# A change to a kernel

A Trainium2 kernel in raw Bass. Each change is traced through the code before it is run; then its result is given, and at the end why.

## The kernel

This version passes the check below. Parts that the changes do not touch are left out, as marked.

~~~python
import concourse.bass as bass
from concourse import mybir
from contextlib import ExitStack
F32 = mybir.dt.float32
I32 = mybir.dt.int32
BF16 = mybir.dt.bfloat16
F16 = mybir.dt.float16
ALU = mybir.AluOpType
ACT = mybir.ActivationFunctionType
AX_X = mybir.AxisListType.X
D = 128
MUL = 32
TILE = 128
TPC = 4
CH = TILE * TPC
LN_EPS = 1e-5
# ... lines 17 to 23 left out
PROJ, ROW2, ROW2_P, ROW2_X, ROW2_D = D + 16, 272, 8, 136, 264
class Chunk:
    def __init__(self, i, slot, turn, ring):
        self.i, self.slot, self.turn, self.ring = i, slot, turn, ring
    def has(self, back):
        return not isinstance(self.i, int) or self.i >= back
    def count(self, back=0):
        return self.i + (1 - back)
    def slot_used(self):
        return not isinstance(self.turn, int) or self.turn > 0
    def landed(self, amount, back=0):
        return (self.turn + (1 - back)) * amount
def run_chunks(eng, n, ring, lags, body, base=0):
    deep = max(lags)
    before = base // ring
# ... lines 39 to 52 left out
def hold(eng, w):
    eng.sem_inc(w["held"], 1)
class Phase:
    def __init__(self, nc, ctx, tag):
        self.nc, self.ctx, self.tag, self.taken = nc, ctx, tag, []
    def sb(self, name, shape, dt=F32):
        return self.ctx.enter_context(self.nc.sbuf_tensor(f"{self.tag}_{name}", shape, dt))
    def ps(self, name, shape=(128, 512), dt=F32):
        return self.ctx.enter_context(self.nc.psum_tensor(f"{self.tag}_{name}", list(shape), dt))
    def sem(self, name):
        s = self.nc.alloc_semaphore(f"{self.tag}_{name}")
        self.taken.append(s)
        return s
    def sems(self, name, n):
        return [self.sem(f"{name}{k}") for k in range(n)]
# ... lines 68 to 71 left out
def tiles(t):
    return t.rearrange("p (t c) -> p t c", t=TPC)
def ln_stats(nc, y, stats, mv, tiles_of=range(TPC), at=0):
    for t in tiles_of:
        nc.vector.bn_stats(stats[:, at + t, :], y[:, t, :])
def ln_aggregate(nc, stats, mv, n):
    last = None
    for t in range(n):
        last = nc.vector.bn_aggr(mv[:, t, :], stats[:, t, :])
    return last
def ln_rstd(nc, act, mv, rstd, eps):
    nc.scalar.activation(rstd, mv, ACT.Ln, bias=eps[:, 0:1])
    act.drain()
    return nc.scalar.activation(rstd, rstd, ACT.Exp, scale=-0.5)
def ln_twice_rstd(nc, act, var, rstd, w):
    nc.scalar.activation(rstd[:, 0, :], var, ACT.Ln, bias=w["eps"][:, 0:1])
    nc.scalar.activation(rstd[:, 1, :], var, ACT.Ln, bias=w["eps2"][:, 0:1], scale=1.0 + LN_EPS)
    act.drain()
    return nc.scalar.activation(rstd[:, :, :], rstd[:, :, :], ACT.Exp, scale=-0.5)
def ln_apply(nc, out, y, mv, rstd):
    last = None
    for t in range(TPC):
        last = nc.vector.tensor_scalar(out[:, t, :], y[:, t, :], mv[:, t, 0:1], rstd[:, t:t + 1],
                                       ALU.subtract, ALU.mult)
    return last
def transpose4(nc, out, rows, ident):
    last = None
    for t in range(TPC):
        last = nc.tensor.transpose(out[:, t * TILE:(t + 1) * TILE], rows[:, t, :], ident[:, :])
    return last
def spread(nc, out, cols, ident):
    last = None
    for t in range(TPC):
        last = nc.tensor.matmul(out[:, t * TILE:(t + 1) * TILE], cols[:, t:t + 1].to_broadcast([128, 128]),
                                ident[:, :], start=True, stop=True)
# ... lines 107 to 109 left out
def build_constants(nc, P, g, A):
# ... lines 111 to 136 left out
    with ExitStack() as ctx:
        Q = Phase(nc, ctx, "prep")
# ... lines 139 to 146 left out
        bias = Q.sb("bias", [3, 2, TPC, D])
# ... lines 148 to 153 left out
        zeroed, made, loaded, transposed, turned, combined, centred, flipped = (
            Q.sem(n) for n in ("zeroed", "made", "loaded", "transposed", "turned", "combined", "centred", "flipped"))
# ... lines 156 to 169 left out
                def load(dst, src):
                    sp.dma_start(dst, src, allow_slow_non_contiguous=True).then_inc(loaded, 16)
                    n_loads[0] += 1
# ... lines 173 to 320 left out
def build_isolated(nc, g, w, T, A):
    N = g.N
# ... lines 323 to 325 left out
    with ExitStack() as ctx:
        P = Phase(nc, ctx, "iso")
        R = 4
        x_in = P.sb("x_in", [128, R, TPC, D])
        xT, x2T = P.sb("xT", [128, 2, CH]), P.sb("x2T", [128, 2, CH])
        x1 = P.sb("x1", [128, R, TPC, D])
        row2 = P.sb("row2", [128, R, TPC, ROW2])
# ... lines 333 to 335 left out
        stats, mv = P.sb("stats", [128, 4, 6]), P.sb("mv", [128, TPC, 2])
        square = P.sb("square", [128, TPC])
        rstd = P.sb("rstd", [128, 2, TPC])
        shift = P.sb("shift", [128, TPC])
        ps_xT, ps_x2T = P.ps("ps_xT"), P.ps("ps_x2T")
# ... lines 341 to 354 stand in the diff
            return part.rearrange("(p t) c -> p t c", t=TPC)
        def pair(ps):
            return ps[:, :].rearrange("p (t c) -> p t c", t=TPC)
        def steps(cs):
            return next(c.i + k + 1 for c, k in zip(cs, LAGS) if c is not None)
        with nc.Block() as block:
            @block.sync
            def _(sp):
                def step(cs):
                    t0, x1c, w2 = cs
                    if t0 is not None:
                        if t0.has(R):
                            sp.wait_ge(pe_["xT"], t0.count(R))
                        sp.dma_start(x_in[:, t0.slot], rows(T.x, t0)).then_inc(x_loaded[t0.slot], 16)
                    def store(c, name, table, tile, sem):
                        sp.wait_ge(sem, c.count())
                        if isinstance(c.i, int) and c.i == n - 1:
                            sp.wait_ge(stored[name][(n - 2) % R], 16 * turns(n - 1, (n - 2) % R, R))
                        sp.dma_start(rows(table, c), tile).then_inc(stored[name][c.slot], 16)
                    if x1c is not None:
# ... lines 375 to 384 stand in the diff
            def _(pool):
                nc.gpsimd.memset(square[:, :], 1.0)
                nc.gpsimd.memset(rstd[:, :, :], 1.0)
                nc.gpsimd.memset(mv[:, :, :], 1.0)
                pool.drain()
# ... lines 390 to 419 stand in the diff
                def step(cs):
                    t0, z1, _, t2, w2 = cs
# ... lines 422 to 447 left out
            def _(act):
# ... lines 449 to 451 left out
                def step(cs):
                    t0, z1, _, t2, w2 = cs
# ... lines 454 to 458 left out
                    if w2 is not None:
                        act.wait_ge(pe_["w"], w2.count())
                        keep_projection(nc, row2[:, w2.slot], pair(ps_w)).then_inc(ac_["row"], 1)
                    if t2 is not None:
# ... lines 463 to 469 stand in the diff
                        last.then_inc(ac_["x2"], 1)
# ... lines 471 to 481 left out
                    act.wait_ge(ve_["stats"], steps(cs))
# ... lines 483 to 488 left out
            def _(dve):
                v = nc.vector
                dve.wait_ge(made, 1)
                def step(cs):
                    _, _, x1c, t2, _ = cs
# ... lines 494 to 525 left out
def project(nc, out, xT, w):
    for t in range(TPC):
        nc.tensor.matmul(out[:, t, 0:PROJ], xT[:, t * TILE:(t + 1) * TILE], w["W2x"][:, :], start=True, stop=False)
        last = nc.tensor.matmul(out[:, t, ROW2_P:ROW2_X], w["ones3"][:, :], w["bias2"][:, 0:D], start=False, stop=True)
    return last
# ... lines 531 to 533 left out
class Sizes:
    def __init__(self, N, E):
        self.N, self.E = N, E
        self.NQ = -(-N // 128)
        self.LE = 125
        self.GT = 4
        self.TT = E // self.LE
        assert E % self.LE == 0 and self.TT % (2 * self.GT) == 0
        self.ED = -(-E // CH) * CH
        self.EC = -(-2 * E // CH) * CH
class Tables:
    pass
def build_sort(nc, g, w, T, A):
    N, E, NQ, LE, GT, TT = g.N, g.E, g.NQ, g.LE, g.GT, g.TT
    GE = GT * LE
# ... lines 549 to 557 stand in the diff
        quot = P.sb("quot", [LE, 2 * TT])
# ... lines 559 to 561 left out
        earlier = P.sb("earlier", [LE, LE])
        below = P.sb("below", [128, 128])
# ... lines 564 to 570 stand in the diff
        oh_lane = P.sb("oh_lane", [LE, 4, 128], BF16)
        oh_quot = P.sb("oh_quot", [LE, 4, NQ], BF16)
        key_row = P.sb("key_row", [128, 2, GE], I32)
# ... lines 574 to 580 left out
        at_d = P.sb("at_d", [LE, 2, GT], I32)
        out_c = P.sb("out_c", [LE, 2, GT, 2], I32)
        out_d = P.sb("out_d", [LE, 2, GT, REC], I32)
# ... lines 584 to 590 stand in the diff
            P.sem(s) for s in ("oh_ready", "updated", "run_copied", "looked", "selected"))
        row_ready, row_used, rec_ready = P.sem("row_ready"), P.sem("row_used"), P.sem("rec_ready")
        keys_landed, attrs_landed, scattered = (P.sems(s, 2) for s in ("keys_landed", "attrs_landed", "scattered"))
        padded = P.sem("padded")
        A_keys = [A["dst"], A["src"]]
        def col(t, c):
            return t[:, c.i:c.i + 1] if isinstance(c.i, int) else t[:, bass.ds(c.i, 1)]
        def group(c):
            s = c.slot // GT
            return Chunk(c.turn * 2 + s, s, c.turn, 2)
        def seg(t, start, size):
            return t[start:start + size] if isinstance(start, int) else t[bass.ds(start, size)]
# ... lines 603 to 615 stand in the diff
                    n_pads += 1
                    at = 1 + used
# ... lines 618 to 622 left out
                def step(cs):
                    c = cs[0]
                    k = step.k
                    first = c.i - k * (TT // GT)
                    if not isinstance(first, int):
                        first = sp.snap(first)
# ... lines 629 to 633 left out
                    if k == 0:
# ... lines 635 to 637 left out
                        for lo, hi, name in ((W_SH, W_SH + N_SH, "edge_attr_4"), (W_LEN, W_LEN + N_LEN, "edge_attr_10")):
                            src = seg(A[name], start, GE)
# ... lines 640 to 666 left out
                def step(cs):
                    c = cs[0]
                    pool.wait_ge(rec_ready, c.count())
                    hold(pool, w)
                    for t in range(GT):
                        pool.indirect_dma_start(T.rec_c, bass.IndirectOffsetOnAxis(ap=at_c[:, c.slot, t:t + 1], axis=0),
                                                out_c[:, c.slot, t, :], None, bounds_check=bound_c, oob_is_err=False)\
                            .then_inc(scattered[c.slot], 16)
                        if step.k == 0:
                            pool.indirect_dma_start(T.rec_d, bass.IndirectOffsetOnAxis(ap=at_d[:, c.slot, t:t + 1], axis=0),
                                                    out_d[:, c.slot, t, :], None, bounds_check=bound_d, oob_is_err=False)\
                                .then_inc(scattered[c.slot], 16)
# ... lines 679 to 686 left out
                    def step(cs):
                        c = cs[0]
                        pe.wait_ge(oh1, c.count())
                        nc.tensor.matmul(ps_look[k][0][:, 0:NQ], oh_lane[:, c.slot % 4, :], oh_quot[:, c.slot % 4, :],
                                         start=isinstance(c.i, int) and c.i == k * TT,
                                         stop=isinstance(c.i, int) and c.i == k * TT + TT - 1).then_inc(hist_done, 1)
# ... lines 693 to 716 left out
            def _(act):
# ... lines 718 to 720 left out
                def step(cs):
                    c = cs[0]
                    if isinstance(c.i, int) and c.i == 2 * TT - 1:
                        return
                    act.wait_ge(updated, c.i + 2)
                    if c.has(1):
                        act.wait_ge(looked, c.count(1))
                    nc.scalar.activation(running[:, (c.slot + 1) % 2, :], ps_run[:, 0:NQ], ACT.Copy).then_inc(run_copied, 1)
                run_chunks(act, 2 * TT, RING, [0], step)
            @block.vector
# ... lines 731 to 737 stand in the diff
                dve.drain()
                v.tensor_copy(lane[:, :], part[:, :])
# ... lines 740 to 748 left out
                def step(cs):
                    if cs[0].has(4):
                        dve.wait_ge(hist_done, cs[0].count(4))
                    one_hots(cs[0], cs[0].slot % 4, oh1)
# ... lines 753 to 763 left out
                dve.drain()
# ... lines 765 to 771 stand in the diff
                        dve.drain()
# ... lines 773 to 797 left out
                        for i in range(2 if k == 0 else 1):
                            first = rank[:, c.slot % 2:c.slot % 2 + 1] if i == 0 else 0.0
# ... lines 800 to 834 left out
    RING = 8
    def __init__(self, P, nc, g, w, table, width, n, backwards):
        self.nc, self.g, self.w, self.table, self.width, self.n, self.back = nc, g, w, table, width, n, backwards
        R = self.RING
        self.rec = P.sb("rec", [128, R, TPC, width], I32)
        self.near = P.sb("near", [128, R, 2, TPC], I32)
        self.same = P.sb("same", [128, R, 2, TPC], BF16)
        self.inner = P.sb("inner", [128, R, TPC])
        self.row = P.sb("row", [128, R, TPC])
        self.to = P.sb("to", [128, R, TPC], I32)
        self.of = P.sb("of", [128, R, 2, TPC], I32)
        self.landed = P.sems("rec_landed", R)
        self.ready = P.sem("idx_ready")
# ... lines 848 to 852 left out
    def rows(self, t, start, off=0):
        part = t[start + off:start + off + CH] if isinstance(start, int) else t[bass.ds(start + off, CH)]
        return part
    def load(self, sp, c, start):
        R = self.rows
        with self.nc.allow_non_contiguous_dma(reason="one word per slot"):
            sp.dma_start(self.rec[:, c.slot], R(self.table, start, 1).rearrange("(t p) w -> p t w", p=128))\
              .then_inc(self.landed[c.slot], 16)
            for k in range(2):
                sp.dma_start(self.near[:, c.slot, k, :],
                             R(self.table, start, 2 * k)[:, 0].rearrange("(t p) -> p t", p=128))\
                  .then_inc(self.landed[c.slot], 16)
# ... lines 865 to 869 left out
        first, last = (1, 0) if self.back else (0, 1)
# ... lines 871 to 904 left out
    return t[:, 0:1] if S.back else t[:, CH - 1:CH]
# ... lines 906 to 982 stand in the diff
    with ExitStack() as ctx:
# ... lines 984 to 990 stand in the diff
        xsT = P.sb("xsT", [128, CH])
# ... lines 992 to 996 left out
        part = P.sb("part", [128, 3, CH])
# ... lines 998 to 1000 left out
        stats, mv = P.sb("stats", [128, 4, 6]), P.sb("mv", [128, 4, 2])
        rstd, shift = P.sb("rstd", [128, 4]), P.sb("shift", [128, 4])
        ps_w = [P.ps(f"ps{k}") for k in range(3)]
        ps_g1, ps_g2, ps_m, ps_o, ps_z = (P.ps("ps_" + k) for k in ("g1", "g2", "m", "o", "z"))
        pe_ = {k: P.sem("pe_" + k) for k in ("tr", "h", "m", "s", "g", "w", "o", "z")}
        ac_ = {k: P.sem("ac_" + k) for k in ("tr", "h", "m", "s", "rstd", "out")}
        ve_ = {k: P.sem("ve_" + k) for k in ("part", "msg", "agg", "y", "stats", "shift")}
        gathered, scattered, saved = P.sems("gathered", R), P.sems("scattered", R), P.sems("saved", R)
        with nc.Block() as block:
            @block.sync
            def _(sp):
                def step(cs):
# ... lines 1013 to 1024 left out
                    if c is not None:
                        start = S.start(sp, c)
                        sp.wait_ge(ac_["out"], c.count())
                        hold(sp, w)
# ... lines 1029 to 1035 stand in the diff
            def _(pool):
                bound = pool.to_reg(g.N - 1)
                def step(cs):
                    c = cs[0]
                    if c is not None:
                        pool.wait_ge(S.ready, c.count())
                        hold(pool, w)
                        S.gather(pool, c, 0, xs, T.x, bound, gathered)
                        S.gather(pool, c, 1, xd, T.x, bound, gathered)
                    c = cs[1]
                    if c is not None:
                        pool.wait_ge(ac_["out"], c.count())
                        hold(pool, w)
                        S.scatter(pool, c, out, T.x1, bound, scattered)
# ... lines 1050 to 1155 left out
            def _(dve):
                v = nc.vector
                def step(cs):
# ... lines 1159 to 1202 left out
                    if mix is not None:
# ... lines 1204 to 1207 left out
                        v.tensor_tensor(part[:, 2, :], ps_g2[:, :], sh[:, 0, :], ALU.mult).then_inc(ve_["part"], 1)
                    if f_y is not None:
# ... lines 1210 to 1216 stand in the diff
def apply_rows(nc, out, y, shift, rstd):
    last = None
    for t in range(TPC):
        last = nc.scalar.activation(out[:, t, :], y[:, t, :], ACT.Identity, bias=shift[:, t:t + 1],
                                    scale=rstd[:, t:t + 1])
    return last
def build_layer1(nc, g, w, T, A):
    n = g.ED // CH
    with ExitStack() as ctx:
# ... lines 1226 to 1232 stand in the diff
        x2T = P.sb("x2T", [128, 2, CH])
        xsT = P.sb("xsT", [128, CH])
# ... lines 1235 to 1241 left out
        stats, mv = P.sb("stats", [128, 4, 6]), P.sb("mv", [128, 4, 2])
        rstd, shift = P.sb("rstd", [128, 4]), P.sb("shift", [128, 4])
        ps = [P.ps(f"ps{k}") for k in range(4)]
        ps_x2T, ps_w = P.ps("ps_x2T"), P.ps("ps_w", (128, 2 * CH))
        projected = ps_w[:, :].rearrange("p (t c) -> p t c", t=TPC)
        pe_ = {k: P.sem("pe_" + k) for k in ("tr", "trd", "m", "z", "x2T", "w")}
        ac_ = {k: P.sem("ac_" + k) for k in ("tr", "trd", "m", "inv", "rstd", "out", "x2T", "row")}
        ve_ = {k: P.sem("ve_" + k) for k in ("sum", "mean", "y", "stats", "shift")}
        gathered, scattered, loaded = P.sems("gathered", R), P.sems("scattered", R), P.sems("loaded", R)
        with nc.Block() as block:
# ... lines 1252 to 1264 stand in the diff
                    hold(sp, w)
# ... lines 1266 to 1273 stand in the diff
                def step(cs):
                    c = cs[0]
                    if c is not None:
                        pool.wait_ge(S.ready, c.count())
                        hold(pool, w)
                        S.gather(pool, c, 0, xs, T.x1, bound, gathered)
                    c = cs[1]
                    if c is not None:
                        pool.wait_ge(ac_["row"], c.count())
                        hold(pool, w)
                        S.scatter(pool, c, out, T.row2, bound, scattered)
                run_chunks(pool, n, R, [0, 6], step)
                for s in range(R):
                    pool.wait_ge(scattered[s], 64 * turns(n, s, R))
            @block.tensor
            def _(pe):
# ... lines 1290 to 1300 stand in the diff
                            pe.wait_ge(ac_["tr"], a.count(1))
                        transpose4(nc, ps[0], xs[:, a.slot], w["ident"]).then_inc(pe_["tr"], 1)
                        if a.has(1):
                            pe.wait_ge(ac_["m"], a.count(1))
                        spread(nc, ps[2], S.same[:, a.slot, 0, :], w["identb"]).then_inc(pe_["m"], 1)
                        pe.wait_ge(loaded[a.slot], a.landed(16))
# ... lines 1307 to 1312 stand in the diff
                        if b.has(1):
                            pe.wait_ge(ve_["y"], b.count(1))
# ... lines 1315 to 1321 left out
                    if t2 is not None:
# ... lines 1323 to 1325 left out
                        transpose4(nc, ps_x2T, out[:, t2.slot, :, ROW2_X:ROW2_X + D], w["ident"]).then_inc(pe_["x2T"], 1)
                run_chunks(pe, n, R, [0, 1, 2, 3], step)
            @block.scalar
            def _(act):
# ... lines 1330 to 1336 stand in the diff
                            act.wait_ge(ve_["sum"], a.count(1))
                        ac(xsT[:, :], ps[0][:, :], ACT.Copy).then_inc(ac_["tr"], 1)
                        act.wait_ge(pe_["m"], a.count())
                        ac(mask[:, :], ps[2][:, :], ACT.Copy).then_inc(ac_["m"], 1)
# ... lines 1341 to 1356 left out
                    if d is not None:
                        act.wait_ge(pe_["x2T"], d.count())
                        if d.has(2):
                            act.wait_ge(pe_["w"], d.count(2))
                        ac(x2T[:, d.slot % 2, :], ps_x2T[:, :], ACT.Copy).then_inc(ac_["x2T"], 1)
# ... lines 1362 to 1383 stand in the diff
                            dve.wait_ge(ac_["out"], d.count(1))
# ... lines 1385 to 1392 stand in the diff
                        dve.wait_ge(ac_["tr"], a.count())
                        dve.wait_ge(ac_["m"], a.count())
                        scan(nc, S, degree[:, k, :], mask[:, :], ones[:, :],
                             None if first else edge_col(S, degree[:, 1 - k, :]), ALU.mult, ALU.add)
# ... lines 1397 to 1423 stand in the diff
    x34 = T.x34.rearrange("n k d -> n (k d)")
    halves = T.row2.rearrange("n (k c) -> (n k) c", k=2)
    HALF = ROW2 // 2
    IDX, SC, SEG, ROW, FIN = 0, 2, 3, 4, 5
    with ExitStack() as ctx:
        P = Phase(nc, ctx, "l2")
        S = Slots(P, nc, g, w, T.rec_c, 2, n, False)
        R = S.RING
# ... lines 1432 to 1452 left out
        stats, mv = P.sb("stats", [128, 4, 6]), P.sb("mv", [128, 4, 2])
        rstd, shift = P.sb("rstd", [128, 2, TPC]), P.sb("shift", [128, 2, TPC])
# ... lines 1455 to 1460 left out
        made = P.sem("made")
        pe_ = {k: P.sem("pe_" + k) for k in ("step", "value", "rows")}
        ac_ = {k: P.sem("ac_" + k) for k in ("spread", "exp", "share", "elu", "rstd", "out")}
        ve_ = {k: P.sem("ve_" + k) for k in ("score", "drop", "num", "top", "z", "y", "stats", "shift")}
# ... lines 1465 to 1468 left out
                def step(cs):
                    c = cs[0]
                    start = S.start(sp, c)
                    if c.slot_used():
                        sp.wait_ge(scattered[c.slot], c.landed(64, 1))
                    hold(sp, w)
                    S.load(sp, c, start)
# ... lines 1476 to 1684 left out
def build_layer3(nc, g, w, T, A):
    n = g.ED // CH
    x_rows = T.x34.rearrange("n k d -> (n k) d")
    IDX, PRE, TURN, REL, KVQ, SEG, ROW, FIN = range(8)
    with ExitStack() as ctx:
        P = Phase(nc, ctx, "l3")
        S = Slots(P, nc, g, w, T.rec_d, REC, n, False)
        R = S.RING
        xs, xd, out = (P.sb(k, [128, R, TPC, D]) for k in ("xs", "xd", "out"))
        xsT, xdT = P.sb("xsT", [128, 2, CH]), P.sb("xdT", [128, 4, CH])
        kind, dt = P.sb("kind", [128, 2, TPC]), P.sb("dt", [128, 2, TPC])
# ... lines 1696 to 1712 left out
        stats, mv = P.sb("stats", [128, 4, 6]), P.sb("mv", [128, 4, 2])
        rstd, shift = P.sb("rstd", [128, 4]), P.sb("shift", [128, 4])
        ps_q_xs, ps_v_xd, ps_pick_h, ps_den, ps_k_rel, ps_fresh, ps_step, ps_num = (
            P.ps("ps_" + k) for k in ("q_xs", "v_xd", "pick_h", "den", "k_rel", "fresh", "step", "num"))
        pe_ = {k: P.sem("pe_" + k) for k in ("step", "z", "kvq", "xs", "pick", "pick2", "xd", "h", "rel", "dw")}
        ac_ = {k: P.sem("ac_" + k) for k in ("out", "q", "exp", "xs", "pick", "pick2", "xd", "h", "rstd", "edw", "edt")}
        ve_ = {k: P.sem("ve_" + k) for k in ("shift", "pick", "pick2", "drop", "y", "qk", "num", "stats",
                                             "msg", "dt")}
        made = P.sem("made")
# ... lines 1722 to 1725 left out
                def step(cs):
                    c = cs[0]
                    start = S.start(sp, c)
                    if c.slot_used():
                        sp.wait_ge(ve_["y"], c.count(R))
                    hold(sp, w)
                    S.load(sp, c, start)
# ... lines 1733 to 2003 left out
def build_program(nc, A, stage="all"):
    g = Sizes(A["x"].shape[0], A["src"].shape[0])
    T = Tables()
    T.x = A["x"]
    def table(name, shape, dt=F32):
        return A[name] if name in A else nc.dram_tensor(name, shape, dt).ap()
    T.x1, T.row2, T.x1_slot = table("x1", [g.N, D]), table("row2", [g.N, ROW2]), table("x1_slot", [g.ED, D])
# ... lines 2011 to 2019 stand in the diff
        for s in order[:last]:
# ... lines 2021 to 2028 left out
def kernel(**inputs):
# ... lines 2030 to 2034 left out
    arrays, A = {}, {}
    for name in _INS:
        a = np.atleast_1d(np.ascontiguousarray(inputs[name]))
        arrays[name] = a
        A[name] = nc.dram_tensor(name, a.shape, _mybir.dt.from_np(a.dtype), kind="ExternalInput").ap()
    n, d = inputs["x"].shape
    A["x34"] = nc.dram_tensor("x34", [n, 2, d], _mybir.dt.float32, kind="ExternalOutput").ap()
# ... lines 2042 to 2044 left out
~~~

## The check

Each version is built for the chip and then run in the instruction-level simulator with its race detector on. The run must end, and the outputs must be finite and agree with the reference within bounds. A version can fail by a data race, a semaphore race, a deadlock, NaN or inf, wrong values, a read of memory that it has not written, or a refusal by the build. The simulator fills memory that was never written with NaN and refuses most reads of bytes that still belong to an earlier tile.

## Change 1, to the kernel above

~~~diff
--- before.py
+++ after.py
@@ -341,14 +341,12 @@
         ps_z = [P.ps(f"ps_z{k}", (128, 2 * CH)) for k in range(2)]
         ps_w = P.ps("ps_w", (128, 2 * CH))
         x_loaded = P.sems("x_loaded", R)
-        stored = {k: P.sems("stored_" + k, R) for k in ("x1", "row2", "x34")}
+        stored = {k: P.sems("stored_" + k, R) for k in ("x1", "row2")}
         pe_ = {k: P.sem("pe_" + k) for k in ("xT", "z", "x2T", "w")}
         ac_ = {k: P.sem("ac_" + k) for k in ("xT", "x2", "x2T", "row", "rstd")}
         ve_ = {k: P.sem("ve_" + k) for k in ("shift", "x1", "h", "stats")}
         made = P.sem("made")
-        GN = 8
-        edge_dst, edge_nv = P.sb("edge_dst", [g.LE, GN], I32), P.sb("edge_nv", [g.LE, GN])
-        dst_loaded, nv_fetched, nv_stored = P.sem("dst_loaded"), P.sem("nv_fetched"), P.sem("nv_stored")
+        dst_loaded, words_loaded, nv_fetched = P.sem("dst_loaded"), P.sem("words_loaded"), P.sem("nv_fetched")
         def rows(table, c):
             start = N - CH if isinstance(c.i, int) and c.i == n - 1 else c.i * CH
             part = table[start:start + CH] if isinstance(start, int) else table[bass.ds(start, CH)]
@@ -375,10 +373,8 @@
                         store(x1c, "x1", T.x1, x1[:, x1c.slot], ve_["x1"])
                     if w2 is not None:
                         store(w2, "row2", T.row2, row2[:, w2.slot], ac_["row"])
-                        store(w2, "x34", T.x34.rearrange("n k d -> n (k d)"),
-                              row2[:, w2.slot, :, ROW2_P:ROW2_D], ac_["row"])
                 run_chunks(sp, n, R, [T0, X1 + 2, W2 + 2], step)
-                for name in ("x1", "row2", "x34"):
+                for name in ("x1", "row2"):
                     for s in range(R):
                         sp.wait_ge(stored[name][s], 16 * turns(n, s, R))
             @block.gpsimd
@@ -390,30 +386,29 @@
                 nc.gpsimd.memset(shift[:, :], 0.0).then_inc(made, 1)
                 bound = pool.to_reg(N - 1)
                 node_vec = A["node_vec"].rearrange("(n a) -> n a", a=1)
-                def step(cs):
-                    c = cs[0]
-                    start = c.i * (GN * g.LE)
-                    if not isinstance(start, int):
-                        start = pool.snap(start)
-                    def edges(t):
-                        part = t[start:start + GN * g.LE] if isinstance(start, int) else t[bass.ds(start, GN * g.LE)]
-                        return part.rearrange("(j p) -> p j", p=g.LE)
-                    if c.has(1):
-                        pool.wait_ge(nv_stored, c.count(1) * 16)
+                def edges(t):
+                    return t.rearrange("(j p) -> p j", p=g.LE)
+                GN = 25
+                def part(k):
+                    return slice(k * GN, (k + 1) * GN)
+                with nc.allow_non_contiguous_dma(reason="one word per edge"):
+                    pool.dma_start(T.ends[:, 0, part(0)], edges(A["dst"])[:, part(0)]).then_inc(dst_loaded, 16)
+                    for k in range(g.TT // GN):
+                        pool.wait_ge(dst_loaded, 16 * (k + 1))
                         hold(pool, w)
-                    with nc.allow_non_contiguous_dma(reason="one word per edge"):
-                        pool.dma_start(edge_dst[:, :], edges(A["dst"])).then_inc(dst_loaded, 16)
-                        pool.wait_ge(dst_loaded, c.count() * 16)
-                        hold(pool, w)
-                        for j in range(GN):
-                            pool.indirect_dma_start(edge_nv[:, j:j + 1], None, node_vec,
-                                                    bass.IndirectOffsetOnAxis(ap=edge_dst[:, j:j + 1], axis=0),
+                        if k + 1 < g.TT // GN:
+                            pool.dma_start(T.ends[:, 0, part(k + 1)], edges(A["dst"])[:, part(k + 1)]).then_inc(dst_loaded, 16)
+                        for j in range(k * GN, (k + 1) * GN):
+                            pool.indirect_dma_start(T.nv[:, j:j + 1], None, node_vec,
+                                                    bass.IndirectOffsetOnAxis(ap=T.ends[:, 0, j:j + 1], axis=0),
                                                     bounds_check=bound, oob_is_err=False).then_inc(nv_fetched, 16)
-                        pool.wait_ge(nv_fetched, c.count() * (16 * GN))
-                        hold(pool, w)
-                        pool.dma_start(edges(T.nv_edge), edge_nv[:, :]).then_inc(nv_stored, 16)
-                run_chunks(pool, g.TT // GN, 1, [0], step)
-                pool.wait_ge(nv_stored, 16 * (g.TT // GN))
+                        if k > 0:
+                            pool.wait_ge(words_loaded, 16 * 3 * k)
+                            hold(pool, w)
+                        for word, name in ((T.ends[:, 1], "src"), (T.kind, "edge_type_64"), (T.ew, "edge_weight")):
+                            pool.dma_start(word[:, part(k)], edges(A[name])[:, part(k)]).then_inc(words_loaded, 16)
+                pool.wait_ge(nv_fetched, 16 * g.TT)
+                pool.wait_ge(words_loaded, 16 * 3 * (g.TT // GN))
             @block.tensor
             def _(pe):
                 mm = nc.tensor.matmul
@@ -463,7 +458,6 @@
                         act.wait_ge(ve_["shift"], t2.count())
                         if t2.slot_used():
                             act.wait_ge(stored["row2"][t2.slot], t2.landed(16, 1))
-                            act.wait_ge(stored["x34"][t2.slot], t2.landed(16, 1))
                         for t in range(TPC):
                             last = ac(row2[:, t2.slot, t, ROW2_X:ROW2_X + D], y2[:, t2.slot % 2, t, :], ACT.Identity,
                                       bias=shift[:, t:t + 1], scale=rstd[:, 1, t:t + 1])
@@ -549,9 +543,7 @@
     RING = 2 * GT
     with ExitStack() as ctx:
         P = Phase(nc, ctx, "sort")
-        ends = P.sb("ends", [LE, 2, TT], I32)
-        kind = P.sb("kind", [LE, TT], I32)
-        ew = P.sb("ew", [LE, TT])
+        ends, kind, ew, nv = T.ends, T.kind, T.ew, T.nv
         part = P.sb("part", [LE, 2 * TT], I32)
         key = P.sb("key", [LE, 2 * TT])
         lane = P.sb("lane", [LE, 2 * TT])
@@ -564,7 +556,6 @@
         zeros = P.sb("zeros", [128, NQ])
         hist = P.sb("hist", [128, 2, NQ])
         base = P.sb("base", [128, 2, NQ])
-        nv = P.sb("nv", [LE, TT])
         row_sum = P.sb("row_sum", [128, 2])
         row_pre = P.sb("row_pre", [128, 2])
         running = P.sb("running", [128, 2, NQ])
@@ -584,7 +575,7 @@
         pad = P.sb("pad", [128, REC], I32)
         ps_look = [[P.ps(f"look{k}{s}") for s in range(2)] for k in range(3)]
         ps_run = P.ps("run")
-        ends_loaded, words_loaded, made = P.sem("ends_loaded"), P.sem("words_loaded"), P.sem("made")
+        made = P.sem("made")
         oh1, hist_done = P.sem("oh1"), P.sem("hist_done")
         sums_ready, pre_done, base_ready = P.sem("sums_ready"), P.sem("pre_done"), P.sem("base_ready")
         oh_ready, updated, run_copied, looked, selected = (
@@ -603,13 +594,7 @@
         with nc.Block() as block:
             @block.sync
             def _(sp):
-                with nc.allow_non_contiguous_dma(reason="one word per edge"):
-                    for k in range(2):
-                        sp.dma_start(ends[:, k, :], A_keys[k].rearrange("(j p) -> p j", p=LE)).then_inc(ends_loaded, 16)
-                    sp.dma_start(kind[:, :], A["edge_type_64"].rearrange("(j p) -> p j", p=LE)).then_inc(words_loaded, 16)
-                    sp.dma_start(ew[:, :], A["edge_weight"].rearrange("(j p) -> p j", p=LE)).then_inc(words_loaded, 16)
-                    sp.dma_start(nv[:, :], T.nv_edge.rearrange("(j p) -> p j", p=LE)).then_inc(words_loaded, 16)
-                    sp.wait_ge(made, 1)
+                sp.wait_ge(made, 1)
                 n_pads = 0
                 for table, width, used, slots in ((T.rec_c, 2, 2 * E, g.EC), (T.rec_d, REC, E, g.ED)):
                     sp.dma_start(table[0:1, :], pad[0:1, 0:width]).then_inc(padded, 16)
@@ -731,7 +716,6 @@
             def _(dve):
                 v = nc.vector
                 dve.wait_ge(made, 1)
-                dve.wait_ge(ends_loaded, 16 * 2)
                 both = ends[:, :, :].rearrange("p k j -> p (k j)")
                 v.tensor_copy(key[:, :], both)
                 v.tensor_scalar(part[:, :], both, 127, None, ALU.bitwise_and)
@@ -765,7 +749,6 @@
                 v.tensor_tensor(base[:, :, :], base[:, :, :], hist[:, :, :], ALU.subtract)
                 dve.drain()
                 v.scalar_tensor_tensor(base[:, 0, :], base[:, 0, :], 1.0, base[:, 1, :], ALU.add, ALU.add).then_inc(base_ready, 1)
-                dve.wait_ge(words_loaded, 16 * 3)
                 for k in range(2):
                     def step(cs):
                         c = cs[0]
@@ -906,77 +889,86 @@
 def turns(n, slot, ring):
     return (n - slot + ring - 1) // ring
 class Finish:
-    EXP, RSTD, SAVE = 1, 3, 7
-    def __init__(self, P, nc, g, w, R, first, source, into, Y, SHIFT):
-        self.nc, self.g, self.w, self.R, self.first, self.source, self.into = nc, g, w, R, first, source, into
-        self.Y, self.SHIFT, self.APPLY = Y, SHIFT, 4
-        self.row = P.sb("f_row", [128, R, TPC, 2 * D])
-        self.low, self.y = P.sb("f_low", [128, 2, TPC, D]), P.sb("f_y", [128, 4, TPC, D])
-        self.stats, self.mv = P.sb("f_stats", [128, 4, 6]), P.sb("f_mv", [128, 2, TPC, 2])
-        self.rstd, self.shift = P.sb("f_rstd", [128, 4, 2, TPC]), P.sb("f_shift", [128, 2, 2, TPC])
+    EXP, Y, RSTD, APPLY, SAVE = 1, 2, 3, 4, 6
+    FT, RING = 8, 4
+    def __init__(self, P, nc, g, w, source, into):
+        self.nc, self.g, self.w, self.source, self.into = nc, g, w, source, into
+        FT, R = self.FT, self.RING
+        self.rows = FT * TILE
+        self.n = -(-g.N // self.rows)
+        self.row = P.sb("f_row", [128, R, FT, 2 * D])
+        self.low, self.y = P.sb("f_low", [128, 2, FT, D]), P.sb("f_y", [128, R, FT, D])
+        self.stats, self.mv = P.sb("f_stats", [128, FT, 6]), P.sb("f_mv", [128, R, FT, 2])
+        self.rstd = P.sb("f_rstd", [128, R, FT])
+        self.shift = P.sb("f_shift", [128, R, FT])
         self.loaded, self.stored = P.sems("f_loaded", R), P.sems("f_stored", R)
         self.exped, self.applied, self.rooted = (P.sem("f_" + k) for k in ("exped", "applied", "rooted"))
         self.read, self.measured, self.shifted = (P.sem("f_" + k) for k in ("read", "measured", "shifted"))
+    def quarter(self, c):
+        return Chunk(c.i, c.slot % self.RING, c.turn * 2 + c.slot // self.RING, self.RING)
     def part(self, table, tile, c):
-        at = (c.i + self.first) * CH
+        at = c.i * self.rows
         if isinstance(at, int):
-            k = min(TILE, (self.g.N - at) // TPC)
-            return table[at:at + k * TPC].rearrange("(p t) c -> p t c", t=TPC), tile[0:k]
-        return table[bass.ds(at, CH)].rearrange("(p t) c -> p t c", t=TPC), tile
+            k = min(TILE, (self.g.N - at) // self.FT)
+            return table[at:at + k * self.FT].rearrange("(p t) c -> p t c", t=self.FT), tile[0:k]
+        return table[bass.ds(at, self.rows)].rearrange("(p t) c -> p t c", t=self.FT), tile
     def load(self, sp, c):
+        c = self.quarter(c)
         if c.slot_used():
-            sp.wait_ge(self.stored[c.slot], c.landed(16, 1))
+            sp.wait_ge(self.read, c.count(self.RING))
         rows, tile = self.part(self.source, self.row[:, c.slot], c)
         sp.dma_start(tile, rows).then_inc(self.loaded[c.slot], 16)
     def write_back(self, sp, c):
+        c = self.quarter(c)
         sp.wait_ge(self.applied, c.count())
-        rows, tile = self.part(self.into, self.row[:, c.slot], c)
-        sp.dma_start(rows, tile).then_inc(self.stored[c.slot], 16)
+        for table in self.into:
+            rows, tile = self.part(table, self.y[:, c.slot], c)
+            sp.dma_start(rows, tile).then_inc(self.stored[c.slot], 16)
     def exp(self, act, c):
+        c = self.quarter(c)
         act.wait_ge(self.loaded[c.slot], c.landed(16))
         if c.has(2):
             act.wait_ge(self.read, c.count(2))
         self.nc.scalar.activation(self.low[:, c.slot % 2], self.row[:, c.slot, :, 0:D], ACT.Exp).then_inc(self.exped, 1)
     def add(self, dve, c):
+        c = self.quarter(c)
         dve.wait_ge(self.exped, c.count())
-        if c.has(4):
-            dve.wait_ge(self.applied, c.count(4))
-        self.nc.vector.scalar_tensor_tensor(self.y[:, c.slot % 4], self.row[:, c.slot, :, 0:D], 0.0,
+        if c.slot_used():
+            dve.wait_ge(self.stored[c.slot], c.landed(32, 1))
+        self.nc.vector.scalar_tensor_tensor(self.y[:, c.slot], self.row[:, c.slot, :, 0:D], 0.0,
                                             self.row[:, c.slot, :, D:2 * D], ALU.max, ALU.add)
     def add_low(self, dve, c):
-        y = self.y[:, c.slot % 4]
+        y = self.y[:, c.slot % self.RING]
         self.nc.vector.scalar_tensor_tensor(y, self.low[:, c.slot % 2], 1.0, y, ALU.min, ALU.add).then_inc(self.read, 1)
     def take_stats(self, dve, c):
-        for t in range(TPC):
-            self.nc.vector.bn_stats(self.stats[:, t, :], self.y[:, c.slot % 4, t, :])
+        for t in range(self.FT):
+            self.nc.vector.bn_stats(self.stats[:, t, :], self.y[:, c.slot % self.RING, t, :])
     def aggregate(self, dve, c):
-        for t in range(TPC):
-            last = self.nc.vector.bn_aggr(self.mv[:, c.slot % 2, t, :], self.stats[:, t, :])
+        for t in range(self.FT):
+            last = self.nc.vector.bn_aggr(self.mv[:, c.slot % self.RING, t, :], self.stats[:, t, :])
         last.then_inc(self.measured, 1)
     def root(self, act, c):
+        k = c.slot % self.RING
         act.wait_ge(self.measured, c.count())
-        ln_twice_rstd(self.nc, act, self.mv[:, c.slot % 2, :, 1], self.rstd[:, c.slot % 4], self.w).then_inc(self.rooted, 1)
+        self.nc.scalar.activation(self.rstd[:, k, :], self.mv[:, k, :, 1], ACT.Ln, bias=self.w["eps2"][:, 0:1],
+                                  scale=1.0 + LN_EPS)
+        act.drain()
+        self.nc.scalar.activation(self.rstd[:, k, :], self.rstd[:, k, :], ACT.Exp, scale=-0.5).then_inc(self.rooted, 1)
     def make_shift(self, dve, c):
+        k = c.slot % self.RING
         dve.wait_ge(self.rooted, c.count())
-        if c.has(2):
-            dve.wait_ge(self.applied, c.count(2))
-        k = c.slot % 2
-        for i in range(2):
-            last = self.nc.vector.scalar_tensor_tensor(self.shift[:, k, i, :], self.mv[:, k, :, 0], -1.0,
-                                                       self.rstd[:, c.slot % 4, i, :], ALU.mult, ALU.mult)
-        last.then_inc(self.shifted, 1)
+        self.nc.vector.scalar_tensor_tensor(self.shift[:, k, :], self.mv[:, k, :, 0], -1.0, self.rstd[:, k, :],
+                                            ALU.mult, ALU.mult).then_inc(self.shifted, 1)
     def apply(self, act, c):
+        k = c.slot % self.RING
         act.wait_ge(self.shifted, c.count())
-        k = c.slot % 2
-        for t in range(TPC):
-            for i in range(2):
-                last = self.nc.scalar.activation(self.row[:, c.slot, t, i * D:(i + 1) * D], self.y[:, c.slot % 4, t, :],
-                                                 ACT.Identity, bias=self.shift[:, k, i, t:t + 1],
-                                                 scale=self.rstd[:, c.slot % 4, i, t:t + 1])
+        for t in range(self.FT):
+            last = self.nc.scalar.activation(self.y[:, k, t, :], self.y[:, k, t, :], ACT.Identity,
+                                             bias=self.shift[:, k, t:t + 1], scale=self.rstd[:, k, t:t + 1])
         last.then_inc(self.applied, 1)
-    def done(self, sp, n):
-        for s in range(self.R):
-            sp.wait_ge(self.stored[s], 16 * turns(n, s, self.R))
+    def done(self, sp):
+        for s in range(self.RING):
+            sp.wait_ge(self.stored[s], 32 * turns(self.n, s, self.RING))
 def build_layer0(nc, g, w, T, A):
     n = g.ED // CH
     IDX, TURN, MIX, WGT, SUM, ROW, FIN, SAVE = 0, 2, 3, 4, 5, 6, 7, 8
@@ -984,7 +976,8 @@
         P = Phase(nc, ctx, "l0")
         S = Slots(P, nc, g, w, T.rec_d, REC, n, False)
         R = S.RING
-        F = Finish(P, nc, g, w, R, 0, T.x34.rearrange("n k d -> n (k d)"), T.x34.rearrange("n k d -> n (k d)"), 2, 4)
+        F = Finish(P, nc, g, w, T.row2[:, ROW2_P:ROW2_D], (T.x34[:, 0, :], T.x34[:, 1, :]))
+        assert F.n == n and R % F.RING == 0
         xs = P.sb("xs", [128, R, TPC, D])
         xd = P.sb("xd", [128, R, TPC, D])
         out = P.sb("out", [128, R, TPC, D])
@@ -1029,7 +1022,7 @@
                         sp.dma_start(S.rows(T.x1_slot, start).rearrange("(t p) c -> p t c", p=128), out[:, c.slot])\
                           .then_inc(saved[c.slot], 16)
                 run_chunks(sp, n, R, [IDX, SAVE, F.SAVE], step)
-                F.done(sp, n)
+                F.done(sp)
                 for s in range(R):
                     sp.wait_ge(saved[s], 16 * turns(n, s, R))
             @block.gpsimd
@@ -1210,7 +1203,7 @@
                         F.take_stats(dve, f_y)
                         dve.drain()
                         F.aggregate(dve, f_y)
-                run_chunks(dve, n, R, [IDX, MIX, WGT, SUM, ROW, FIN, F.Y, F.SHIFT], step)
+                run_chunks(dve, n, R, [IDX, MIX, WGT, SUM, ROW, FIN, F.Y, F.APPLY], step)
         end_phase(nc, P)
 def make_shift(nc, shift, mv, rstd):
     return nc.vector.scalar_tensor_tensor(shift[:, :], mv[:, :, 0], -1.0, rstd[:, :], ALU.mult, ALU.mult)
@@ -1226,7 +1219,6 @@
         P = Phase(nc, ctx, "l1")
         S = Slots(P, nc, g, w, T.rec_d, REC, n, False)
         R = S.RING
-        F = Finish(P, nc, g, w, R, n, T.x34.rearrange("n k d -> n (k d)"), T.x34.rearrange("n k d -> n (k d)"), 4, 6)
         xs = P.sb("xs", [128, R, TPC, D])
         xd = P.sb("xd", [128, R, TPC, D])
         out = P.sb("out", [128, R, TPC, ROW2])
@@ -1252,13 +1244,7 @@
             @block.sync
             def _(sp):
                 def step(cs):
-                    if cs[0] is not None:
-                        F.load(sp, cs[0])
-                    if cs[1] is not None:
-                        F.write_back(sp, cs[1])
                     c = cs[0]
-                    if c is None:
-                        return
                     start = S.start(sp, c)
                     if c.slot_used():
                         sp.wait_ge(scattered[c.slot], c.landed(64, 1))
@@ -1266,8 +1252,7 @@
                     S.load(sp, c, start)
                     sp.dma_start(xd[:, c.slot], S.rows(T.x1_slot, start).rearrange("(t p) c -> p t c", p=128))\
                       .then_inc(loaded[c.slot], 16)
-                run_chunks(sp, n, R, [0, F.SAVE], step)
-                F.done(sp, n)
+                run_chunks(sp, n, R, [0], step)
             @block.gpsimd
             def _(pool):
                 bound = pool.to_reg(g.N - 1)
@@ -1290,11 +1275,6 @@
                 mm = nc.tensor.matmul
                 def step(cs):
                     a, b, t2, w2 = cs
-                    if w2 is not None:
-                        pe.wait_ge(ac_["x2T"], w2.count())
-                        if w2.has(1):
-                            pe.wait_ge(ac_["row"], w2.count(1))
-                        project(nc, projected, x2T[:, w2.slot % 2, :], w).then_inc(pe_["w"], 1)
                     if a is not None:
                         pe.wait_ge(gathered[a.slot], a.landed(64))
                         if a.has(1):
@@ -1307,6 +1287,11 @@
                         if a.has(1):
                             pe.wait_ge(ac_["trd"], a.count(1))
                         transpose4(nc, ps[1], xd[:, a.slot], w["ident"]).then_inc(pe_["trd"], 1)
+                    if w2 is not None:
+                        pe.wait_ge(ac_["x2T"], w2.count())
+                        if w2.has(1):
+                            pe.wait_ge(ac_["row"], w2.count(1))
+                        project(nc, projected, x2T[:, w2.slot % 2, :], w).then_inc(pe_["w"], 1)
                     if b is not None:
                         pe.wait_ge(ve_["mean"], b.count())
                         pe.wait_ge(ac_["trd"], b.count())
@@ -1330,7 +1315,7 @@
                 nc.scalar.preload_act_table_set(ACT_SET)
                 ac = nc.scalar.activation
                 def step(cs):
-                    a, b, d, w2, f_exp, f_root, f_apply = cs
+                    a, b, d, w2 = cs
                     if a is not None:
                         act.wait_ge(pe_["tr"], a.count())
                         if a.has(1):
@@ -1362,22 +1347,14 @@
                     if w2 is not None:
                         act.wait_ge(pe_["w"], w2.count())
                         keep_projection(nc, out[:, w2.slot], projected).then_inc(ac_["row"], 1)
-                    if f_root is not None:
-                        F.root(act, f_root)
-                    if f_exp is not None:
-                        F.exp(act, f_exp)
-                    if f_apply is not None:
-                        F.apply(act, f_apply)
-                run_chunks(act, n, R, [0, 1, 2, 3, F.EXP, F.RSTD, F.APPLY], step)
+                run_chunks(act, n, R, [0, 1, 2, 3], step)
             @block.vector
             def _(dve):
                 v = nc.vector
                 v.memset(ones[:, :], 1.0)
                 def step(cs):
-                    m, a, b, d, f_y, f_shift = cs
+                    m, a, b, d = cs
                     dve.drain()
-                    if f_shift is not None:
-                        F.make_shift(dve, f_shift)
                     if d is not None:
                         dve.wait_ge(ac_["rstd"], d.count())
                         if d.has(1):
@@ -1385,8 +1362,6 @@
                         make_shift(nc, shift, mv, rstd).then_inc(ve_["shift"], 1)
                     if m is not None:
                         S.index(dve, m)
-                    if f_y is not None:
-                        F.add(dve, f_y)
                     if a is not None:
                         k = a.slot % 2
                         first = isinstance(a.i, int) and a.i == 0
@@ -1397,27 +1372,21 @@
                         scan(nc, S, sums[:, k, :], mask[:, :], xsT[:, :],
                              None if first else edge_col(S, sums[:, 1 - k, :]), ALU.mult, ALU.add)\
                             .then_inc(ve_["sum"], 1)
-                    dve.drain()
-                    if f_y is not None:
-                        F.add_low(dve, f_y)
-                        dve.drain()
-                        F.take_stats(dve, f_y)
-                        dve.drain()
-                        F.aggregate(dve, f_y)
+                    if b is not None:
+                        dve.wait_ge(pe_["z"], b.count())
+                        v.scalar_tensor_tensor(y[:, b.slot % 2], tiles(ps[3][:, :]), 0.0, xd[:, b.slot], ALU.max, ALU.add)\
+                            .then_inc(ve_["y"], 1)
+                        dve.drain()
+                        ln_stats(nc, y[:, b.slot % 2], stats, mv)
+                        dve.drain()
+                        ln_aggregate(nc, stats, mv, TPC).then_inc(ve_["stats"], 1)
                     if a is not None:
+                        dve.drain()
                         dve.wait_ge(ac_["inv"], a.count())
                         if a.has(2):
                             dve.wait_ge(pe_["z"], a.count(2))
                         v.tensor_tensor(mean[:, k, :], sums[:, k, :], inv[:, :], ALU.mult).then_inc(ve_["mean"], 1)
-                    if b is not None:
-                        dve.wait_ge(pe_["z"], b.count())
-                        v.scalar_tensor_tensor(y[:, b.slot % 2], tiles(ps[3][:, :]), 0.0, xd[:, b.slot], ALU.max, ALU.add)\
-                            .then_inc(ve_["y"], 1)
-                        dve.drain()
-                        ln_stats(nc, y[:, b.slot % 2], stats, mv)
-                        dve.drain()
-                        ln_aggregate(nc, stats, mv, TPC).then_inc(ve_["stats"], 1)
-                run_chunks(dve, n, R, [0, 2, 3, 4, F.Y, F.SHIFT], step)
+                run_chunks(dve, n, R, [0, 2, 3, 4], step)
         end_phase(nc, P)
 def build_layer2(nc, g, w, T, A):
     n = g.EC // CH
@@ -2011,9 +1980,10 @@
     T.x34 = A["x34"]
     T.rec_c = table("rec_c", [g.EC + 2, 2], I32)
     T.rec_d = table("rec_d", [g.ED + 2, REC], I32)
-    T.nv_edge = table("nv_edge", [g.E])
     with ExitStack() as ctx:
         P = Phase(nc, ctx, "w")
+        T.ends, T.kind = P.sb("ends", [g.LE, 2, g.TT], I32), P.sb("kind", [g.LE, g.TT], I32)
+        T.ew, T.nv = P.sb("ew", [g.LE, g.TT]), P.sb("nv", [g.LE, g.TT])
         w = build_constants(nc, P, g, A)
         order = ["iso", "sort", "l0", "l1", "l2", "l3"]
         last = len(order) if stage == "all" else order.index(stage) + 1
~~~

### Trace

1. Hunks in order.
 - iso allocations: `stored["x34"]`, `edge_dst`, `edge_nv` and `nv_stored` go; `words_loaded` arrives.
 - iso SP: the x34 store and its final wait go.
 - iso Pool: the edge words go straight into `T.ends`, `T.nv`, `T.kind`, `T.ew`, 25 columns at a time.
 - iso ACT: one wait on `stored["x34"]` goes.
 - sort: four tiles become the T ones; its loads and both wait groups go.
 - Finish: 8-row tiles, ring of 4, in-place apply on `y`, two stores, source `T.row2`.
 - l0: new Finish call, an assertion, DVE lag `F.APPLY`.
 - l1: Finish removed; PE and DVE blocks reordered.
 - build_program: `nv_edge` goes; four persistent SBUF tiles are added.

2. iso Pool, `dst_loaded`. The first DMA gives 16. Trip k waits `16 * (k + 1)` before issuing part k+1, so only one dst DMA is in flight at each wait. k=0 waits 16, k=1 waits 32, and the last trip issues none. Indirect reads of `T.ends[:, 0, j:j+1]` touch only part k, which has landed, while part k+1 writes other columns. No race here.

3. `words_loaded`. Three DMAs per trip give 48. Trip k>0 waits `16 * 3 * k`, the whole of what has been issued, before three more: 48 at k=1, 96 at k=2. No later increment can fill an earlier count. `nv_fetched` has many DMAs in flight, but its only wait is for the total, `16 * g.TT`. The shared-semaphore hazard that the Trainium skill describes under DMA increments of 16 needs a partial wait, and none exists.

4. Does `g.TT // GN` cover every column? `Sizes` gives TT = E/125 with TT % 8 == 0; E is not printed. If E is 25000, TT is 200 and there are 8 trips. The final wait `16 * g.TT` needs every j issued, so a TT not divisible by 25 would hang. The old l0 and l1 chunks covered N with 2n pieces of 512; N=50000 and E=25000 fit that (n=49), and then `F.n` = ceil(50000/1024) = 49 meets the assertion. Printed lines do not decide the sizes; the two constants are mutually consistent.

5. Descriptor load on the Pool queue. Each word DMA has 125*25 = 3125 one-word runs. Outstanding at the words wait: 9375 words, 3125 for the next dst, 3125 indirect, so 15625. With rings over 16 partitions and 16-byte descriptors, as the Trainium skill's DMA page gives them, and 16 KiB per partition, a side holds 16384 in all. The wait on `words_loaded` keeps the next batch back. Older fetches could still be draining, but nothing printed shows an overflow.

6. Sort reads `ends`, `kind`, `ew`, `nv` with no semaphore of its own. The writers are Pool DMAs in iso, and Pool leaves the block only after `nv_fetched` and `words_loaded` reach their totals; `dst_loaded` was fully waited too. Bodies of `end_phase` are left out, but the DRAM tables x1 and row2 depend on the same phase boundary. Dtypes: `T.nv` and `T.ew` default to F32, ends and kind are I32, as before.

7. Finish source. iso stored `row2[..., ROW2_P:ROW2_D]` (columns 8 to 264, 256 floats) into x34; the same floats sit in `T.row2`. l0 scatters only to `T.x1`; l1 scatters to row2 after l0 ends. So l0 reads isolated values for every row.

8. Both output columns now use the eps2 form. Is column 0 wrong? Formerly it had var + eps, now (1+eps)·var + eps2. With eps 1e-5 and variance near 1 the relative change is well below 5e-6. That is far below an ordinary bound; only rows of nearly zero variance would show it.

9. `quarter`. Outer slot 5, turn 0 becomes slot 1, turn 1, RING 4; outer slot 0, turn 1 becomes slot 0, turn 2. This equals i%4 and i//4. Chunk 48 becomes slot 0, turn 12. A symbolic outer turn of 0 with slot 6 gives turn 1, correct for chunk 6.

10. Row ring. `load` of i waits `read` ≥ i-3, so chunk i-4 has passed `add_low`, which itself followed exp and add. For i=4 the wait is 1. Nothing else reads `row`, since `apply` works on `y`. `low` is guarded by `read` count(2).

11. y ring. `add` of i waits `stored[slot]` ≥ 32·(i//4): chunk 4 waits 32, both stores of chunk 0. The next stores to that slot come after `applied`, after this add, so the count is exact. The end wait is 32*turns(49,0,4) = 32*13.

12. Is `shift[k]` overwritten while apply(i-4) reads it? `make_shift` dropped its `applied` wait. DVE had passed add(i) two steps earlier, whose `stored` wait implies SP had seen `applied` for i-4. Covered. `rstd[k]`: root(i) on ACT follows apply(i-4), which waited for `shifted` of i-4, with an `act.drain()` between. `mv[k]`: make_shift(i-4) waited `rooted`, and it precedes aggregate(i) on DVE, with a `dve.drain()` between.

13. In-place apply against statistics: `shifted` follows `rooted`, which follows `measured`, after bn_stats drained. The write is ordered.

14. Deadlock in l0. DVE step s adds s-2 and needs write_back(s-6) in SP step s. That needs apply(s-6), ACT step s-2. SP's load(s) needs read(s-4), DVE step s-2. The save of s-8 is printed last in the SP step, hence after write_back. No cycle appears; SP's middle lines are omitted.

15. Last chunk: at=49152, 848 rows, 848/8 = 106 partitions, exact. Partitions 106 to 127 hold chunk 44's old rows in slot 0, finite and not stored.

16. l1 DVE. Now z(s-3) is awaited before mean(s-2). PE's z(s-3) needs mean(s-3), from DVE step s-1, ve y(s-4), PE's `project` of chunk s-5 with its waits on ACT, and PE a(s-2), whose waits are on ACT chunk s-3, on gathers and on `loaded`. None needs mean(s-2). The later `inv` wait is looser, and y/stats of s-3 are guarded by the step's opening waits on `rstd` of s-4 and `out` of s-5.

17. l1 PE. `project` moves behind a. No new cycle.

18. Space: Finish in l0 gains 4096 in low, 8192 in y and under 1 KiB of small tiles; the T tiles add 4000 bytes per partition at TT=200. The total cannot be formed.

19. The riskiest new access is the shift and y reuse with no `applied` wait; `dve.wait_ge(self.stored[c.slot], c.landed(32, 1))` closes it. The residual risks are the space total and sizes not printed. The forecast is that the version passes.

Verdict before the run: it passes the check (chance of passing: 80 in 100).

### Result

The version passed the check. It also gave the right result on a Trainium2 chip.

## Why change 1 passed

A near version produced NaN or inf:

~~~text
NonfiniteError: x34 has 11264 nan elements, 68.75% of the runs that the gather moves
~~~

From that version to this one:

~~~diff
--- before.py
+++ after.py
@@ -922,6 +922,7 @@
         c = self.quarter(c)
         sp.wait_ge(self.applied, c.count())
-        rows, tile = self.part(self.into, self.y[:, c.slot], c)
-        sp.dma_start(rows, tile).then_inc(self.stored[c.slot], 16)
+        for table in self.into:
+            rows, tile = self.part(table, self.y[:, c.slot], c)
+            sp.dma_start(rows, tile).then_inc(self.stored[c.slot], 16)
     def exp(self, act, c):
         c = self.quarter(c)
@@ -934,5 +935,5 @@
         dve.wait_ge(self.exped, c.count())
         if c.slot_used():
-            dve.wait_ge(self.stored[c.slot], c.landed(16, 1))
+            dve.wait_ge(self.stored[c.slot], c.landed(32, 1))
         self.nc.vector.scalar_tensor_tensor(self.y[:, c.slot], self.row[:, c.slot, :, 0:D], 0.0,
                                             self.row[:, c.slot, :, D:2 * D], ALU.max, ALU.add)
@@ -968,5 +969,5 @@
     def done(self, sp):
         for s in range(self.RING):
-            sp.wait_ge(self.stored[s], 16 * turns(self.n, s, self.RING))
+            sp.wait_ge(self.stored[s], 32 * turns(self.n, s, self.RING))
 def build_layer0(nc, g, w, T, A):
     n = g.ED // CH
@@ -976,5 +977,5 @@
         S = Slots(P, nc, g, w, T.rec_d, REC, n, False)
         R = S.RING
-        F = Finish(P, nc, g, w, T.row2[:, ROW2_P:ROW2_D], T.x34[:, 1, :])
+        F = Finish(P, nc, g, w, T.row2[:, ROW2_P:ROW2_D], (T.x34[:, 0, :], T.x34[:, 1, :]))
         assert F.n == n and R % F.RING == 0
         xs = P.sb("xs", [128, R, TPC, D])
~~~

The change removes the other writers of `x34` that are printed ahead of layer 2: the iso store and layer 1's `Finish`. What remains there is layer 0's `write_back`, whose `for table in self.into` runs over `(T.x34[:, 0, :], T.x34[:, 1, :])`. Its 49 chunks cover all rows if N is 50000, a size that is not printed. Both columns are therefore written before the later phases read `x34`.

The near version passed only `T.x34[:, 1, :]`, so no printed store ahead of layer 2 wrote column 0. The simulator fills unwritten memory with NaN, and the message reports 11264 NaN elements in `x34`. That is 88 runs of 128 floats, and 88 of 128 is 68.75%, which is consistent with a gather of 128 one-column runs. The message does not name the gather; it is likely one in a layer after layer 1. The rule comes from the check: memory must be written before it is read.

The second store also doubles the count. Each slot turn adds 32, so `c.landed(32, 1)` and `32 * turns(...)` wait for both DMAs. A count of 16 could be met by partial completions of the two DMAs, as the Trainium skill's DMA page says of two DMAs sharing a semaphore. The near version, with one store, was consistent at 16.

The trace in hindsight. The forecast was right. Step 11 decided most: it counts both stores, "`stored[slot]` ≥ 32·(i//4)", and 13 turns for slot 0 of 49 chunks. Step 15 recounts to 848 rows and 106 partitions. Step 1 lists the removed writers and step 7 recalls the iso store; no step asks who writes column 0 of `x34` after them, which is the place where the near version failed.

Steps 4 and 15 rest on a guess at N and E, step 6 on the left-out `end_phase`, step 8 on the unprinted value of `eps2`, and step 14 on left-out SP lines. The pass settles that those sizes, the space total of step 18 and the accuracy doubt of step 8 stayed within the check. The chip run gave the right result; it proves no descriptor margin for step 5.

To carry over. When a change removes stores to an output table and leaves one writer, list every column that later phases read and confirm that the remaining writer covers each. If that adds a second DMA on one semaphore, recount each wait on it.
